# A change to a kernel

A Trainium2 kernel in raw Bass. Each change is traced through the code before it is run; then its result is given, and at the end why.

## The inputs

From the reference program:

~~~python
kernel_name = 'mk_cond_seq_d4_seqx_r8_7e983a'
~~~

The reference program's inputs, by name, type and shape:

~~~text
x: float32 [32, 32, 128]
itok_B_0_15: int32 [32]
itok_B_34_63: int32 [32]
fside_Bx16xSxS_0: float32 [32, 16, 32, 32]
itok_B_0_7: int32 [32]
condB_gatescore: float32 [32]
mask_Bx1xSxS_bk0: bool [32, 1, 32, 32]
L0_cond_down_W: float32 [32, 128]
L0_cond_down_b: float32 [32]
L0_cond_up_W: float32 [128, 32]
L0_cond_up_b: float32 [128]
L0_cond_expert_W: float32 [16, 32, 32]
L0_cond_expert_b: float32 [16, 32]
L0_cond_domain_emb: float32 [16, 32]
L0_cond_ln_gamma: float32 [128]
L0_cond_ln_beta: float32 [128]
L1_cond_W_ada: float32 [128, 256]
L1_cond_b_ada: float32 [256]
L1_cond_Wq: float32 [128, 128]
L1_cond_bq: float32 [128]
L1_cond_Wk: float32 [128, 128]
L1_cond_bk: float32 [128]
L1_cond_Wv: float32 [128, 128]
L1_cond_bv: float32 [128]
L1_cond_Wo: float32 [128, 128]
L1_cond_bo: float32 [128]
L1_cond_W1: float32 [128, 512]
L1_cond_b1: float32 [512]
L1_cond_W2: float32 [512, 128]
L1_cond_b2: float32 [128]
L1_cond_g2: float32 [128]
L1_cond_beta2: float32 [128]
L2_cond_Wi: float32 [8, 128, 512]
L2_cond_bi: float32 [8, 512]
L2_cond_Wo: float32 [8, 512, 128]
L2_cond_bo: float32 [8, 128]
L2_cond_gamma: float32 [8, 128]
L2_cond_beta: float32 [8, 128]
L3_cond_Wq: float32 [128, 128]
L3_cond_bq: float32 [128]
L3_cond_Wk: float32 [128, 128]
L3_cond_bk: float32 [128]
L3_cond_Wv: float32 [128, 128]
L3_cond_bv: float32 [128]
L3_cond_Wo: float32 [128, 128]
L3_cond_bo: float32 [128]
L3_cond_W1: float32 [128, 512]
L3_cond_b1: float32 [512]
L3_cond_W2: float32 [512, 128]
L3_cond_b2: float32 [128]
L3_cond_gamma1: float32 [128]
L3_cond_beta1: float32 [128]
L3_cond_gamma2: float32 [128]
L3_cond_beta2: float32 [128]
~~~

## The kernel

This version passes the check below. Parts that the changes do not touch are left out, as marked.

~~~python
import math
from contextlib import ExitStack
import concourse.bass as bass
from concourse import mybir
F32 = mybir.dt.float32
I32 = mybir.dt.int32
U8 = mybir.dt.uint8
ALU = mybir.AluOpType
ACT = mybir.ActivationFunctionType
AX = mybir.AxisListType
P = 128
B, S, D = 32, 32, 128
NB = P // S
NT = B // NB
H, DH = 16, 8
HG = 4
H4 = H // HG
A = 32
E0, E2 = 16, 8
FF = 512
C = FF // P
VW = H4 * DH + H4
SLOTS = 4
EPS = 1e-5
EPS2 = 1e-12
NEG = -1e30
TWO_PI = 2 * math.pi
PI_A = 6.28125
PI_B = 0.00193500518798828125
PI_C = TWO_PI - PI_A - PI_B
ROUND = 1.5 * 2.0**23
COLS = [
# ... lines 33 to 37 left out
COL = {}
_at = 0
for _n, _w in COLS:
    COL[_n] = (_at, _w)
    _at += _w
NCOL = _at
(C_DOWN_B, C_FREQ, C_PHASE, C_IOTA, C_BV1, C_G2, C_BETA2, C_BV3, C_G31, C_B31, C_G32, C_B32) = range(12)
C_B1_1, C_B1_3 = 12, 16
ROWS = ["g0", "be0", "bqkv1", "bk1", "bv1", "bo1", "b21", "bqkv3", "bk3", "bv3", "bo3", "b23"]
ROW = {n: i * D for i, n in enumerate(ROWS)}
NROW = len(ROWS) * D
STEPS = """
ada    sp   100/2300 -    ;
fs     sp   100/2500 -    ;
wl     sp   1500/8000 -   ;
down   pe   300  -    ;
gelu0  act  300  gelu ; down
expert pe   424  -    ; gelu0
# ... lines 56 to 68 left out
xbo1   pool 417  -    ; aff_b
mask1  pool 1100 -    ; fs
qkv1   pe   750  -    ; ev_b
qkvb1  dve  470  -    ; qkv1
vw1    sp   100/2300 - ; qkvb1
vr1    sp   100/2500 - ; vw1
qkt1   dve  335  -    ; qkvb1
qbd1   pool 1001 -    ; qkt1
kex1   dve  602  -    ; qkt1
# ... lines 78 to 99 left out
fo1    pe   1050 -    ; act1
res2   dve  202  -    ; fo1 xb21
tr_d   pe   134  -    ; res2
ev_d   act  158  -    ; tr_d
xbo2   pool 417  -    ; res2 wl
e1     pe   1200 -    ; ev_d wl
eve1   act  478  -    ; e1
et     pe   481  -    ; eve1
eb     dve  602  -    ; et
# ... lines 109 to 119 left out
ev_f   act  344  -    ; tr_f
xbo3   pool 417  -    ; aff_e
qkv3   pe   750  -    ; ev_f
qkvb3  dve  470  -    ; qkv3
vw3    sp   100/2300 - ; qkvb3
vr3    sp   100/2500 - ; vw3
qkt3   dve  335  -    ; qkvb3
qbd3   pool 1001 -    ; qkt3
kex3   dve  602  -    ; qkt3
# ... lines 129 to 150 left out
fo3    pe   1050 -    ; act3
res5   dve  202  -    ; fo3 xb23
gate   dve  263  -    ; res5
store  sp   100/2000 - ; gate
"""
STEP = {}
for _line in STEPS.strip().splitlines():
# ... lines 158 to 160 left out
    STEP[_name] = (_engine, _ns[0], _ns[-1] if len(_ns) > 1 else 0, _table, _deps.split())
DRAIN = {"down": "gelu0", "expert": "ebias", "up": "res0", "tr_b": "ev_b", "qkv1": "qkvb1", "sc1": "sb1",
# ... lines 163 to 166 left out
SLOT_USES = {
    "adav": [("ada", ["aff_b"])],
    "fm": [("fs", ["sb1"])],
    "wexp": [("wl", ["e2", "aff_e"])],
    "qkv": [("qkvb1", ["qkt1", "vw1"]), ("qkvb3", ["qkt3", "vw3"])],
    "vdram": [("vw1", ["vr1"]), ("vw3", ["vr3"])],
    "qkt": [("qkt1", ["qbd1", "kex1"]), ("qkt3", ["qbd3", "kex3"])],
    "qbd": [("qbd1", ["sc1"]), ("qbd3", ["sc3"])],
# ... lines 175 to 180 left out
    "cxt": [("evct1", ["wo1"]), ("evct3", ["wo3"])],
    "hg": [("act1", ["fo1"]), ("eb", ["e2"]), ("act3", ["fo3"])],
}
TRANSFERS = {"ada": 1, "fs": 1, "wl": 2 * NB, "vw1": 1, "vr1": H4, "vw3": 1, "vr3": H4}
BANKS = 8
SIGNAL = 60
TABLE_NS = 1300
TABLE_BIAS = 15000
TILE_NS = 2000
START_NS = 14000
def plan():
    succ = {n: [] for n in STEP}
    for n, (_, _, _, _, deps) in STEP.items():
        for d in deps:
            succ[d].append(n)
    tail = {}
    for n in reversed(list(STEP)):
        _, ns, land, _, _ = STEP[n]
        tail[n] = ns + land + SIGNAL + max([tail[m] for m in succ[n]], default=0)
    starts, ends = {}, {}
    for buf, uses in SLOT_USES.items():
        for writer, readers in uses:
            starts.setdefault(writer, []).append((buf, readers))
    rank = {(n, t): tail[n] - TILE_NS * t for n in STEP for t in range(NT)}
    end = {}
    owner = {}
    bank_of, previous, order = {}, {}, []
    left = {e: [(n, t) for n in STEP for t in range(NT) if STEP[n][0] == e] for e in
            ("pe", "dve", "act", "pool", "sp")}
    free = {e: START_NS for e in left}
    free["sp"] = 0
    table = None
    held_until = [0] * BANKS
    def freed(what):
        if what not in owner:
            return 0
        readers, t = owner[what]
        times = [end.get((r, t)) for r in readers]
        return None if None in times else max(times)
    while any(left.values()):
        best = None
        for e, steps in left.items():
            for n, t in steps:
                _, ns, land, tab, deps = STEP[n]
                at = free[e]
                times = [end.get((d, t)) for d in deps]
                if None in times:
                    continue
                at = max([at] + [x + SIGNAL for x in times])
                slots = [freed((buf, t % SLOTS)) for buf, _ in starts.get(n, [])]
                if None in slots:
                    continue
                at = max([at] + [x + SIGNAL for x in slots])
                bank = None
                if n in DRAIN:
                    others = [end.get((d, t)) for d in STEP[DRAIN[n]][4] if d != n]
                    if None in others:
                        continue
                    banks = [(freed(i), i) for i in range(BANKS)]
                    banks = [(x, i) for x, i in banks if x is not None]
                    if not banks:
                        continue
                    x, bank = min(banks)
                    at = max(at, x + SIGNAL)
                cost = ns
                score = at - rank[n, t] * 1e-3
                switch = e == "act" and tab != "-" and tab != table
                if switch:
                    cost += TABLE_NS
                key = (at + (TABLE_BIAS if switch else 0), -rank[n, t])
                if best is None or True:
                    cand = (e, n, t, at, cost, bank, switch)
                    best = best or []
                    best.append(cand)
        by_engine = {}
        for c in best:
            by_engine.setdefault(c[0], []).append(c)
        choice = None
        for e, cs in by_engine.items():
            first = min(c[3] for c in cs)
            ready = [c for c in cs if c[3] <= first + WINDOW.get(e, 0)]
            pick = max(ready, key=lambda c: rank[c[1], c[2]] - (TABLE_BIAS if c[6] else 0) - (c[3] - first))
            if choice is None or pick[3] < choice[3]:
                choice = pick
        e, n, t, at, cost, bank, switch = choice
        _, ns, land, tab, deps = STEP[n]
        left[e].remove((n, t))
        order.append((n, e, t))
        if e == "act" and tab != "-":
            table = tab
        free[e] = at + cost
        end[n, t] = at + cost + land
        before = []
        for buf, readers in starts.get(n, []):
            before.append(owner.get((buf, t % SLOTS), ([], 0)))
            owner[buf, t % SLOTS] = (readers, t)
        if bank is not None:
            before.append(owner.get(bank, ([], 0)))
            owner[bank] = ([DRAIN[n]], t)
            bank_of[n, t] = bank
        previous[n, t] = [(r, bt) for readers, bt in before for r in readers]
    return order, bank_of, previous, max(end.values())
WINDOW = {"act": 1500}
ORDER, BANK_OF, PREVIOUS, PLANNED_NS = plan()
def build(nc, a, out):
    ctx = ExitStack()
    with ctx:
        def sb(name, shape, dt=F32):
            return ctx.enter_context(nc.sbuf_tensor(name, shape, dt))
        def sem(name):
            return ctx.enter_context(nc.semaphore(name))
        vdram = a["vdram"]
        bank = [ctx.enter_context(nc.psum_tensor(f"bank{i}", [P, 512], F32)) for i in range(8)]
        tab = sb("tab", [P, NCOL])
        rows = sb("rows", [P, NROW])
        up33 = sb("up33", [A + 1, D])
        evec0 = sb("evec0", [E0 + 1, 2 * A])
        idx0 = sb("idx0", [E0 + 1, B], I32)
        idx1 = sb("idx1", [P, B], I32)
        idx2 = sb("idx2", [E2, B], I32)
        gate = sb("gate", [P, NT])
        mask_u8 = sb("mask_u8", [P, NT * S], U8)
        mask_add = sb("mask_add", [P, NT, S])
        def col(name, lo=0, n=None):
            at, w = COL[name]
            return tab[:, at + lo:at + lo + (w if n is None else n)]
        def cvec(i, parts=P):
            at = COL["cvec"][0] + i
            return tab[0:parts, at:at + 1]
        def row(name, n=D):
            return rows[:, ROW[name]:ROW[name] + n]
        ident = col("ident")
# ... lines 313 to 319 left out
        f2 = sb("f2", [E2, 4, B])
        eidx = sb("eidx", [1, B], I32)
# ... lines 322 to 330 left out
        xt = sb("xt", [P, NT, P])
# ... lines 332 to 338 left out
        selv = sb("selv", [P, SLOTS, 3 * D])
# ... lines 340 to 352 left out
        evec2 = cxt[0:E2].rearrange("p k q -> p (k q)")
        ada_b = cx[0:B, 0:2].rearrange("p k q -> p (k q)")
        wexp = sb("wexp", [P, SLOTS, NB, 2 * FF])
        done = {name: sem("done_" + name) for name in STEP if STEP[name][0] != "sp"}
        loaded = {n: sem("loaded_" + n) for n in
                  ("xt", "x", "tab0", "tab1", "tab3", "rows", "small0", "small1", "idx2", "evec2", "gate", "mask")}
        landed = {n: [sem(f"landed_{n}_{k}") for k in range(SLOTS)] for n in TRANSFERS}
        eidx_ready = sem("eidx_ready")
        oh0_ready = sem("oh0_ready")
        oh2_ready = sem("oh2_ready")
        angle_ready = sem("angle_ready")
        silu_ready = sem("silu_ready")
        wsel_mm = sem("wsel_mm")
        bias0_mm = sem("bias0_mm")
        wsel_ready = sem("wsel_ready")
# ... lines 368 to 372 left out
        dchain = sem("dve_chain")
        achain = sem("act_chain")
        pchain = sem("pool_chain")
        stored = sem("stored")
        def arrived(eng, name, t):
            eng.wait_ge(landed[name][t % SLOTS], 16 * TRANSFERS[name] * (t // SLOTS + 1))
        def reuse(eng, name, t):
            for reader, rt in PREVIOUS[name, t]:
                if reader in landed:
                    arrived(eng, reader, rt)
                else:
                    eng.wait_ge(done[reader], rt + 1)
        block = ctx.enter_context(nc.Block())
        @block.sync
        def _(sp):
            t1 = COL["wqkv1"][0]
            t3 = COL["wqkv3"][0]
            sp.dma_start(idx2[:], bass.AP(a["idx2"].tensor, 0, [[0, E2], [1, B]])).then_inc(loaded["idx2"], 16)
            sp.dma_start(idx0[:], bass.AP(a["idx0"].tensor, 0, [[0, E0 + 1], [1, B]])).then_inc(loaded["small0"], 16)
            sp.dma_start(tab[:, 0:t1], a["tab"][:, 0:t1]).then_inc(loaded["tab0"], 16)
            sp.dma_start(experts0, a["experts0"]).then_inc(loaded["small0"], 16)
            sp.dma_start(evec0[:], a["evec0"]).then_inc(loaded["small0"], 16)
            sp.dma_start(xt[:].rearrange("p t s -> p (t s)"), a["xt"]).then_inc(loaded["xt"], 16)
            sp.dma_start(up33[:], a["up33"]).then_inc(loaded["small0"], 16)
            sp.dma_start(x_in[:], a["x"].rearrange("t p d -> p t d")).then_inc(loaded["x"], 16)
            sp.dma_start(idx1[:], bass.AP(a["idx1"].tensor, 0, [[0, P], [1, B]])).then_inc(loaded["small1"], 16)
            sp.dma_start(ada_b, bass.AP(a["ada_b"].tensor, 0, [[0, B], [1, 2 * D]])).then_inc(loaded["small1"], 16)
            sp.dma_start(rows[:], bass.AP(a["rows"].tensor, 0, [[0, P], [1, NROW]])).then_inc(loaded["rows"], 16)
            sp.dma_start(tab[:, t1:t3], a["tab"][:, t1:t3]).then_inc(loaded["tab1"], 16)
            sp.dma_start(mask_u8[:], a["mask"]).then_inc(loaded["mask"], 16)
            sp.dma_start(evec2, a["evec2"]).then_inc(loaded["evec2"], 16)
            sp.dma_start(gate[:], a["gate"]).then_inc(loaded["gate"], 16)
            sp.dma_start(tab[:, t3:NCOL], a["tab"][:, t3:NCOL]).then_inc(loaded["tab3"], 16)
            for name, engine, t in ORDER:
                if engine != "sp":
                    continue
                k = t % SLOTS
                layer = name[-1]
                if name != "store":
                    reuse(sp, name, t)
                    sig = landed[name][k]
                if name == "ada":
                    if t == 0:
                        sp.wait_ge(emb_ready, 1)
                    for_tokens = emb[t * NB:(t + 1) * NB, None, :].broadcast_to([NB, S, 2 * D])
                    sp.dma_start(adav[:, k, :], for_tokens).then_inc(sig, 16)
                elif name == "fs":
                    sp.dma_start(fm[:, k].rearrange("p h k -> p (h k)"), a["fside"][t]).then_inc(sig, 16)
                elif name == "wl":
                    if t == 0:
                        sp.wait_ge(eidx_ready, 1)
                    for b in range(NB):
                        e = sp.value_load(eidx[0:1, t * NB + b:t * NB + b + 1], min_val=0, max_val=E2 - 1)
                        sp.dma_start(wexp[:, k, b, :],
                                     a["wexp"][bass.ds(e, 1), :, :].rearrange("o p n -> (o p) n")).then_inc(sig, 16)
                        sp.dma_start(selv[b * S:(b + 1) * S, k, :],
                                     a["eout2"][bass.ds(e, 1), :].broadcast_to([S, 3 * D])).then_inc(sig, 16)
                elif name in ("vw1", "vw3"):
                    sp.wait_ge(done["qkvb" + layer], t + 1)
                    sp.dma_start(vdram[k], qkv[:, k, 2 * D:3 * D]).then_inc(sig, 16)
                elif name in ("vr1", "vr3"):
                    arrived(sp, "vw" + layer, t)
                    for h in range(H4):
                        sp.dma_start(vrep[h * S:(h + 1) * S, k],
                                     vdram[k].rearrange("(b s) d -> s b d", b=NB)).then_inc(sig, 16)
                elif name == "store":
                    sp.wait_ge(done["gate"], t + 1)
                    sp.dma_start(out[t], nrm[:, t, :]).then_inc(stored, 16)
            sp.wait_ge(stored, 16 * NT)
        @block.tensor
        def _(pe):
            pe.wait_ge(loaded["small0"], 64)
            pe.wait_ge(oh0_ready, 1)
            for o in range(A):
                mm = pe.matmul(bank[3 + o // 16][0:A, (o % 16) * B:(o % 16 + 1) * B],
                               experts0[:, o * A:(o + 1) * A], oh0[:, 0, :], start=True, stop=True)
            mm.then_inc(wsel_mm, 1)
            pe.matmul(bank[5][0:A, 0:B], evec0[:, 0:A], oh0[:, 0, :], start=True, stop=False)
            pe.matmul(bank[5][0:A, 0:B], evec0[:, A:2 * A], oh0[:, 1, :], start=False, stop=True).then_inc(bias0_mm, 1)
            def once_emb():
                pe.wait_ge(silu_ready, 1)
                pe.wait_ge(loaded["tab0"], 16)
                pe.matmul(bank[6][0:B, 0:2 * D], silu_t[:], col("w_ada"), start=True, stop=True).then_inc(emb_mm, 1)
            def once_bi():
                pe.wait_ge(oh2_ready, 1)
                pe.wait_ge(loaded["evec2"], 16)
                for c in range(C):
                    mm = pe.matmul(bank[7][:, c * B:(c + 1) * B], evec2[:, c * P:(c + 1) * P], oh2[:],
                                   start=True, stop=True)
                mm.then_inc(bi_mm, 1)
# ... lines 463 to 465 left out
            pe.wait_ge(emb_ready, 1)
            pe.wait_ge(bi_ready, 1)
            pe.wait_ge(preset, 4)
            pe.wait_ge(loaded["xt"], 16)
            def transpose(dst, src):
                return pe.transpose(dst, src, ident)
            for name, engine, t in ORDER:
                if engine != "pe":
# ... lines 474 to 488 left out
                elif name in ("tr_b", "tr_d"):
                    pe.wait_ge(done["aff_b" if name == "tr_b" else "res2"], t + 1)
                    mm = transpose(ps[:, 0:P], res[:, t, :])
                elif name in ("tr_c", "tr_f", "tr_g"):
                    pe.wait_ge(done["norm_" + layer], t + 1)
                    mm = transpose(ps[:, 0:P], nrm[:, t, :])
                elif name in ("qkv1", "qkv3"):
                    pe.wait_ge(loaded["tab" + layer], 16)
                    pe.wait_ge(done["ev_b" if layer == "1" else "ev_f"], t + 1)
                    mm = pe.matmul(ps[:, 0:3 * D], xt[:, t, :], col("wqkv" + layer), start=True, stop=True)
                elif name in ("sc1", "sc3"):
# ... lines 500 to 523 left out
                elif name in ("ff1", "ff3"):
                    pe.wait_ge(done["ev_c" if layer == "1" else "ev_g"], t + 1)
                    for c in range(C):
                        mm = pe.matmul(ps[:, c * P:(c + 1) * P], col("w1" + layer, c * P, P), xt[:, t, :],
# ... lines 528 to 532 left out
                                       start=(c == 0), stop=(c == C - 1))
                elif name == "e1":
                    pe.wait_ge(done["ev_d"], t + 1)
                    arrived(pe, "wl", t)
                    for b in range(NB):
                        mm = pe.matmul(ps[b * S:(b + 1) * S, :], xt[:, t, b * S:(b + 1) * S],
                                       wexp[:, k, b, 0:FF], start=True, stop=True, tile_position=(0, b * S))
                elif name == "et":
                    pe.wait_ge(done["eve1"], t + 1)
# ... lines 542 to 552 left out
        def _(act):
            chain = [0]
            def link(ins):
                chain[0] += 1
                ins.then_inc(achain, 1)
                act.wait_ge(achain, chain[0])
            act.wait_ge(angle_ready, 1)
            link(act.activation(silu_t[:], ang[:, 0, :], ACT.Sin))
            act.activation(silu_t[:], silu_t[:], ACT.Silu).then_inc(silu_ready, 1)
            act.wait_ge(preset, 4)
            act.wait_ge(loaded["tab0"], 16)
            table = ["none"]
            for name, engine, t in ORDER:
                if engine != "act":
                    continue
                k = t % SLOTS
                layer = name[-1]
# ... lines 570 to 608 left out
                elif name == "eve1":
                    act.wait_ge(done["e1"], t + 1)
                    ins = act.activation(pt[:, k].rearrange("p c q -> p (c q)"), bank[BANK_OF["e1", t]][:], ACT.Copy)
                elif name == "gelu2":
# ... lines 613 to 617 left out
        def _(dve):
            chain = [0]
            def link(ins):
                chain[0] += 1
                ins.then_inc(dchain, 1)
                dve.wait_ge(dchain, chain[0])
            dve.memset(hid2[A:A + 1, :, :], 1.0).then_inc(preset, 1)
            dve.memset(eps[:, 0:1], EPS).then_inc(preset, 1)
            dve.memset(eps[:, 1:2], EPS2).then_inc(preset, 1)
            dve.wait_ge(loaded["idx2"], 16)
            link(dve.tensor_copy(f2[:, 0, :], idx2[:]))
            link(dve.tensor_scalar(f2[:, 1, :], f2[:, 0, :], 0.0, float(E2), ALU.is_lt, ALU.mult))
            link(dve.tensor_tensor(f2[:, 2, :], f2[:, 0, :], f2[:, 1, :], ALU.add))
            link(dve.tensor_scalar(f2[:, 3, :], f2[:, 2, :], 0.0, float(E2 - 1), ALU.max, ALU.min))
            dve.tensor_copy(eidx[:], f2[0:1, 3, :]).then_inc(eidx_ready, 1)
            dve.wait_ge(loaded["small0"], 64)
            dve.wait_ge(loaded["tab0"], 16)
            link(dve.tensor_copy(f0[:, 0, :], idx0[:]))
            link(dve.tensor_scalar(f0[:, 1, :], f0[:, 0, :], 0.0, float(E0 - 1), ALU.max, ALU.min))
            link(dve.tensor_tensor(f0[:, 2, :], f0[:, 0, :], f0[:, 1, :], ALU.not_equal))
            link(dve.tensor_scalar(f0[:, 3, :], f0[:, 2, :], float(E0 + 1), None, ALU.mult))
            link(dve.tensor_tensor(f0[:, 2, :], f0[:, 1, :], f0[:, 3, :], ALU.add))
            link(dve.tensor_scalar(f0[:, 3, :], f0[:, 2, :], float(E0), None, ALU.min))
            dve.tensor_scalar(oh0[:, 0, :], f0[:, 3, :], cvec(C_IOTA, E0 + 1), None, ALU.is_equal)
            dve.tensor_scalar(oh0[:, 1, :], f0[:, 1, :], cvec(C_IOTA, E0 + 1), None, ALU.is_equal).then_inc(oh0_ready, 1)
            dve.wait_ge(loaded["small1"], 32)
            link(dve.tensor_copy(ang[:, 0, :], idx1[:]))
            link(dve.tensor_scalar(ang[:, 1, :], ang[:, 0, :], 40.0, cvec(C_FREQ), ALU.mult, ALU.mult))
            link(dve.tensor_scalar(ang[:, 2, :], ang[:, 1, :], cvec(C_PHASE), 1.0 / TWO_PI, ALU.add, ALU.mult))
            link(dve.tensor_scalar(ang[:, 3, :], ang[:, 2, :], ROUND, ROUND, ALU.add, ALU.subtract))
            link(dve.scalar_tensor_tensor(ang[:, 0, :], ang[:, 3, :], -PI_A, ang[:, 1, :], ALU.mult, ALU.add))
            link(dve.scalar_tensor_tensor(ang[:, 1, :], ang[:, 3, :], -PI_B, ang[:, 0, :], ALU.mult, ALU.add))
            link(dve.scalar_tensor_tensor(ang[:, 2, :], ang[:, 3, :], -PI_C, ang[:, 1, :], ALU.mult, ALU.add))
            link(dve.tensor_scalar(ang[:, 1, :], ang[:, 2, :], cvec(C_PHASE), 3.1415925, ALU.add, ALU.min))
            dve.tensor_scalar(ang[:, 0, :], ang[:, 1, :], -3.1415925, None, ALU.max).then_inc(angle_ready, 1)
            dve.tensor_scalar(oh2[:], f2[:, 3, :], cvec(C_IOTA, E2), None, ALU.is_equal).then_inc(oh2_ready, 1)
            dve.wait_ge(wsel_mm, 1)
            for n in range(2):
                dve.tensor_copy(wsel[:, 16 * n:16 * n + 16, :].rearrange("a o b -> a (o b)"), bank[3 + n][0:A, :])
            dve.wait_ge(bias0_mm, 1)
            dve.tensor_copy(bias0[:], bank[5][0:A, 0:B]).then_inc(wsel_ready, 1)
            dve.wait_ge(emb_mm, 1)
            dve.tensor_tensor(emb[:], bank[6][0:B, 0:2 * D], ada_b, ALU.add).then_inc(dchain, 1)
            chain[0] += 1
            dve.wait_ge(dchain, chain[0])
            dve.tensor_scalar(emb[:, 0:D], emb[:, 0:D], 1.0, None, ALU.add).then_inc(emb_ready, 1)
            dve.wait_ge(bi_mm, 1)
            dve.tensor_copy(bi_sel[:].rearrange("p c b -> p (c b)"), bank[7][:, 0:C * B]).then_inc(bi_ready, 1)
            dve.wait_ge(wsel_ready, 1)
            dve.wait_ge(preset, 4)
            dve.wait_ge(loaded["x"], 16)
            dve.wait_ge(loaded["rows"], 16)
            dve.wait_ge(loaded["gate"], 16)
            prev_norm = {"a": "res0", "b": "aff_a", "c": "res1", "e": "res3", "f": "aff_e", "g": "res4"}
            for name, engine, t in ORDER:
# ... lines 673 to 754 left out
                elif name == "res3":
                    dve.wait_ge(done["e2"], t + 1)
                    dve.wait_ge(done["xbo2"], t + 1)
                    ins = dve.tensor_tensor(res[:, t, :], bank[BANK_OF["e2", t]][:, 0:D], resb[:, t, :], ALU.add)
                elif name == "res5":
# ... lines 760 to 768 left out
        def _(pool):
            chain = [0]
            def link(ins):
                chain[0] += 1
                ins.then_inc(pchain, 1)
                pool.wait_ge(pchain, chain[0])
            pool.wait_ge(loaded["tab0"], 16)
            pool.tensor_copy(
                vbd[:].rearrange("p k b g w -> p (k b g) w")[:, :, H4 * DH:VW],
                col("seq_mask")[:, None, :].broadcast_to([P, SLOTS * NB * HG, H4])).then_inc(preset, 1)
            pool.wait_ge(loaded["mask"], 16)
            link(pool.tensor_scalar(mask_add[:].rearrange("p t k -> p (t k)"), mask_u8[:], NEG, None, ALU.mult))
            pool.wait_ge(loaded["rows"], 16)
            for name, engine, t in ORDER:
                if engine != "pool":
                    continue
                k = t % SLOTS
                layer = name[-1]
                reuse(pool, name, t)
                if name == "aff_a":
                    pool.wait_ge(done["norm_a"], t + 1)
                    link(pool.tensor_tensor(res[:, t, :], nrm[:, t, :], row("g0"), ALU.mult))
                    ins = pool.tensor_tensor(res[:, t, :], res[:, t, :], row("be0"), ALU.add)
                elif name == "aff_e":
                    pool.wait_ge(done["norm_e"], t + 1)
                    link(pool.tensor_tensor(res[:, t, :], nrm[:, t, :], selv[:, k, D:2 * D], ALU.mult))
                    link(pool.tensor_tensor(res[:, t, :], res[:, t, :], selv[:, k, 2 * D:3 * D], ALU.add))
                    ins = pool.tensor_copy(x_in[:, t, :], res[:, t, :])
                elif name in ("xbo1", "xbo3"):
                    pool.wait_ge(done["aff_b" if layer == "1" else "aff_e"], t + 1)
                    ins = pool.tensor_tensor(resb[:, t, :], res[:, t, :], row("bo" + layer), ALU.add)
                elif name == "mask1":
                    arrived(pool, "fs", t)
                    ins = pool.tensor_tensor(fm[:, k], fm[:, k], mask_add[:, t, None, :].broadcast_to([P, H, S]),
                                             ALU.add)
                elif name in ("qbd1", "qbd3"):
                    pool.wait_ge(done["qkt" + layer], t + 1)
                    at = COL["cvec"][0] + 20
                    ins = pool.tensor_tensor(qbd[:, k], qkt[:, k, 0, :, None, :].broadcast_to([P, HG, NB, S]),
                                             tab[:, None, at:at + NB, None].broadcast_to([P, HG, NB, S]), ALU.mult)
                elif name in ("sub1", "sub3"):
                    pool.wait_ge(done["mx" + layer], t + 1)
                    ins = pool.tensor_tensor(sc[:, k], sc[:, k], mx[:, t, :, None].broadcast_to([P, H, S]),
                                             ALU.subtract)
                elif name == "xb21":
                    pool.wait_ge(done["res1"], t + 1)
                    ins = pool.tensor_tensor(resb[:, t, :], res[:, t, :], row("b21"), ALU.add)
                elif name == "xbo2":
                    pool.wait_ge(done["res2"], t + 1)
                    arrived(pool, "wl", t)
                    ins = pool.tensor_tensor(resb[:, t, :], res[:, t, :], selv[:, k, 0:D], ALU.add)
                elif name == "xb23":
                    pool.wait_ge(done["res4"], t + 1)
                    link(pool.tensor_tensor(resb[:, t, :], res[:, t, :], row("b23"), ALU.add))
                    ins = pool.tensor_tensor(resb[:, t, :], resb[:, t, :], x_in[:, t, :], ALU.subtract)
                ins.then_inc(done[name], 1)
def kernel(**inputs):
# ... lines 826 to 830 left out
    f = np.float32
    def cols(a):
        return np.ascontiguousarray(a.reshape(-1, P).T)
    def chunks(w):
        return w.reshape(C, P, -1).transpose(1, 0, 2).reshape(P, -1)
    p = np.arange(P)
    cvec = np.zeros((P, 32), f)
# ... lines 838 to 851 left out
    parts = {
        "ident": np.eye(P, dtype=f), "down_wt": v["L0_cond_down_W"].T, "seq_mask": seq_mask,
        "head_mask": ((p[:, None] % S) // DH == np.arange(H4)[None, :]).astype(f), "cvec": cvec,
        "w_ada": v["L1_cond_W_ada"],
        "causal": np.where(np.arange(S)[None, :] <= (p % S)[:, None], 0.0, NEG).astype(f),
    }
# ... lines 858 to 861 left out
    tab = np.concatenate([parts[n] for n, _ in COLS], 1)
    rows = np.concatenate([v[n] for n in (
        "L0_cond_ln_gamma", "L0_cond_ln_beta", "L1_cond_bq", "L1_cond_bk", "L1_cond_bv", "L1_cond_bo", "L1_cond_b2",
        "L3_cond_bq", "L3_cond_bk", "L3_cond_bv", "L3_cond_bo", "L3_cond_b2")])
    experts0 = np.concatenate([v["L0_cond_expert_W"].reshape(E0, A * A), np.eye(A, dtype=f).reshape(1, A * A)])
    evec0 = np.concatenate([np.concatenate([v["L0_cond_expert_b"], v["L0_cond_domain_emb"]], 1),
                            np.zeros((1, 2 * A), f)])
# ... lines 869 to 886 left out
    for name, x in laid.items():
        x = np.ascontiguousarray(x)
        arrays[f"in_{name}"] = x
        aps[name] = nc.dram_tensor(f"in_{name}", x.shape, _mybir.dt.from_np(x.dtype), kind="ExternalInput").ap()
    out = nc.dram_tensor("out_0", (NT, P, D), _mybir.dt.float32, kind="ExternalOutput").ap()
    aps["vdram"] = nc.dram_tensor("vdram", (SLOTS, P, D), _mybir.dt.float32, kind="Internal").ap()
# ... lines 893 to 896 left out
~~~

## The check

Each version is built for the chip and then run in the instruction-level simulator with its race detector on. The run must end, and the outputs must be finite and agree with the reference within bounds. A version can fail by a data race, a semaphore race, a deadlock, NaN or inf, wrong values, a read of memory that it has not written, or a refusal by the build. The simulator fills memory that was never written with NaN and refuses most reads of bytes that still belong to an earlier tile. The race detector takes semaphore waits and drains, with what follows from them, as order. Queue order serves between TensorE's matmuls and transposes, except in the row-tile case below; on another engine it does not order a compute instruction's write after an earlier compute instruction's read, whatever the distance. It also counts as data races, when nothing orders them, two engines on one PSUM bank and 32-partition quadrant, reads included; two matmuls from different row tiles of one tiling mode into one bank and quadrant; and two Pool instructions in which different Q7 cores both read or both write the same 16 partitions, the cores being counted from each operand's start partition. A wait on an engine's compute instruction covers its earlier compute instructions. Most reads of SBUF or PSUM bytes last written under another tensor's name are refused, padding included.

## Change 1, to the kernel above

~~~diff
--- before.py
+++ after.py
@@ -47,9 +47,12 @@
 ROW = {n: i * D for i, n in enumerate(ROWS)}
 NROW = len(ROWS) * D
 STEPS = """
-ada    sp   100/2300 -    ;
-fs     sp   100/2500 -    ;
-wl     sp   1500/8000 -   ;
+ada    sp   100/600 -    ;
+fs     sp   100/1000 -    ;
+wl0    sp   500/2100 -    ; wl2@-1
+wl1    sp   500/2100 -    ; wl3@-1
+wl2    sp   500/2100 -    ; wl0
+wl3    sp   500/2100 -    ; wl1
 down   pe   300  -    ;
 gelu0  act  300  gelu ; down
 expert pe   424  -    ; gelu0
@@ -70,8 +73,8 @@
 mask1  pool 1100 -    ; fs
 qkv1   pe   750  -    ; ev_b
 qkvb1  dve  470  -    ; qkv1
-vw1    sp   100/2300 - ; qkvb1
-vr1    sp   100/2500 - ; vw1
+vw1    sp   100/300  -    ; qkvb1
+vr1    sp   400/1200 -    ; vw1
 qkt1   dve  335  -    ; qkvb1
 qbd1   pool 1001 -    ; qkt1
 kex1   dve  602  -    ; qkt1
@@ -101,8 +104,8 @@
 res2   dve  202  -    ; fo1 xb21
 tr_d   pe   134  -    ; res2
 ev_d   act  158  -    ; tr_d
-xbo2   pool 417  -    ; res2 wl
-e1     pe   1200 -    ; ev_d wl
+xbo2   pool 417  -    ; res2 wl2 wl3
+e1     pe   1200 -    ; ev_d wl2 wl3
 eve1   act  478  -    ; e1
 et     pe   481  -    ; eve1
 eb     dve  602  -    ; et
@@ -121,8 +124,8 @@
 xbo3   pool 417  -    ; aff_e
 qkv3   pe   750  -    ; ev_f
 qkvb3  dve  470  -    ; qkv3
-vw3    sp   100/2300 - ; qkvb3
-vr3    sp   100/2500 - ; vw3
+vw3    sp   100/300  -    ; qkvb3
+vr3    sp   400/1200 -    ; vw3
 qkt3   dve  335  -    ; qkvb3
 qbd3   pool 1001 -    ; qkt3
 kex3   dve  602  -    ; qkt3
@@ -151,7 +154,7 @@
 fo3    pe   1050 -    ; act3
 res5   dve  202  -    ; fo3 xb23
 gate   dve  263  -    ; res5
-store  sp   100/2000 - ; gate
+store  sp   100/300  -    ; gate
 """
 STEP = {}
 for _line in STEPS.strip().splitlines():
@@ -167,7 +170,8 @@
 SLOT_USES = {
     "adav": [("ada", ["aff_b"])],
     "fm": [("fs", ["sb1"])],
-    "wexp": [("wl", ["e2", "aff_e"])],
+    "wexp02": [("wl0", ["e2", "aff_e"])],
+    "wexp13": [("wl1", ["e2", "aff_e"])],
     "qkv": [("qkvb1", ["qkt1", "vw1"]), ("qkvb3", ["qkt3", "vw3"])],
     "vdram": [("vw1", ["vr1"]), ("vw3", ["vr3"])],
     "qkt": [("qkt1", ["qbd1", "kex1"]), ("qkt3", ["qbd3", "kex3"])],
@@ -181,36 +185,38 @@
     "cxt": [("evct1", ["wo1"]), ("evct3", ["wo3"])],
     "hg": [("act1", ["fo1"]), ("eb", ["e2"]), ("act3", ["fo3"])],
 }
-TRANSFERS = {"ada": 1, "fs": 1, "wl": 2 * NB, "vw1": 1, "vr1": H4, "vw3": 1, "vr3": H4}
+TRANSFERS = {"ada": 1, "fs": 1,  "vw1": 1, "vr1": H4, "vw3": 1, "vr3": H4}
 BANKS = 8
 SIGNAL = 60
+DMA_NS = 2000
 TABLE_NS = 1300
 TABLE_BIAS = 15000
 TILE_NS = 2000
-START_NS = 14000
+START_NS = 11000
 def plan():
     succ = {n: [] for n in STEP}
     for n, (_, _, _, _, deps) in STEP.items():
         for d in deps:
-            succ[d].append(n)
+            if "@" not in d:
+                succ[d].append(n)
     tail = {}
     for n in reversed(list(STEP)):
         _, ns, land, _, _ = STEP[n]
         tail[n] = ns + land + SIGNAL + max([tail[m] for m in succ[n]], default=0)
-    starts, ends = {}, {}
+    starts = {}
     for buf, uses in SLOT_USES.items():
         for writer, readers in uses:
             starts.setdefault(writer, []).append((buf, readers))
     rank = {(n, t): tail[n] - TILE_NS * t for n in STEP for t in range(NT)}
     end = {}
     owner = {}
-    bank_of, previous, order = {}, {}, []
+    bank_of, previous, started, order = {}, {}, {}, []
     left = {e: [(n, t) for n in STEP for t in range(NT) if STEP[n][0] == e] for e in
             ("pe", "dve", "act", "pool", "sp")}
     free = {e: START_NS for e in left}
     free["sp"] = 0
     table = None
-    held_until = [0] * BANKS
+    dma_free = 0
     def freed(what):
         if what not in owner:
             return 0
@@ -218,58 +224,48 @@
         times = [end.get((r, t)) for r in readers]
         return None if None in times else max(times)
     while any(left.values()):
-        best = None
+        choice = None
         for e, steps in left.items():
+            able, seen = [], set()
             for n, t in steps:
+                if n in seen:
+                    continue
+                seen.add(n)
                 _, ns, land, tab, deps = STEP[n]
-                at = free[e]
-                times = [end.get((d, t)) for d in deps]
-                if None in times:
-                    continue
-                at = max([at] + [x + SIGNAL for x in times])
-                slots = [freed((buf, t % SLOTS)) for buf, _ in starts.get(n, [])]
-                if None in slots:
-                    continue
-                at = max([at] + [x + SIGNAL for x in slots])
+                inputs = [end.get((d, t)) for d in deps if "@" not in d]
+                inputs += [end.get((d[:-3], t - 1)) for d in deps if "@" in d and t > 0]
+                freed_at = [freed((buf, t % SLOTS)) for buf, _ in starts.get(n, [])]
                 bank = None
                 if n in DRAIN:
-                    others = [end.get((d, t)) for d in STEP[DRAIN[n]][4] if d != n]
-                    if None in others:
+                    inputs += [end.get((d, t)) for d in STEP[DRAIN[n]][4] if d != n]
+                    open_banks = [(x, i) for i, x in enumerate(map(freed, range(BANKS))) if x is not None]
+                    if not open_banks:
                         continue
-                    banks = [(freed(i), i) for i in range(BANKS)]
-                    banks = [(x, i) for x, i in banks if x is not None]
-                    if not banks:
-                        continue
-                    x, bank = min(banks)
-                    at = max(at, x + SIGNAL)
-                cost = ns
-                score = at - rank[n, t] * 1e-3
-                switch = e == "act" and tab != "-" and tab != table
-                if switch:
-                    cost += TABLE_NS
-                key = (at + (TABLE_BIAS if switch else 0), -rank[n, t])
-                if best is None or True:
-                    cand = (e, n, t, at, cost, bank, switch)
-                    best = best or []
-                    best.append(cand)
-        by_engine = {}
-        for c in best:
-            by_engine.setdefault(c[0], []).append(c)
-        choice = None
-        for e, cs in by_engine.items():
-            first = min(c[3] for c in cs)
-            ready = [c for c in cs if c[3] <= first + WINDOW.get(e, 0)]
-            pick = max(ready, key=lambda c: rank[c[1], c[2]] - (TABLE_BIAS if c[6] else 0) - (c[3] - first))
-            if choice is None or pick[3] < choice[3]:
-                choice = pick
-        e, n, t, at, cost, bank, switch = choice
-        _, ns, land, tab, deps = STEP[n]
+                    x, bank = min(open_banks)
+                    freed_at.append(x)
+                if None in inputs or None in freed_at:
+                    continue
+                at = max([free[e]] + [x + SIGNAL for x in inputs + freed_at])
+                able.append((at, n, t, bank, e == "act" and tab not in ("-", table)))
+            if not able:
+                continue
+            first = min(c[0] for c in able)
+            pick = max((c for c in able if c[0] <= first + WINDOW.get(e, 0)),
+                       key=lambda c: rank[c[1], c[2]] - TABLE_BIAS * c[4] - (c[0] - first))
+            if choice is None or pick[0] < choice[1][0]:
+                choice = e, pick
+        e, (at, n, t, bank, switch) = choice
+        _, ns, land, tab, _ = STEP[n]
         left[e].remove((n, t))
         order.append((n, e, t))
         if e == "act" and tab != "-":
             table = tab
-        free[e] = at + cost
-        end[n, t] = at + cost + land
+        free[e] = at + ns + TABLE_NS * switch
+        end[n, t] = free[e]
+        if land:
+            dma_free = max(dma_free, free[e]) + land
+            end[n, t] = dma_free + DMA_NS
+        started[n, t] = at
         before = []
         for buf, readers in starts.get(n, []):
             before.append(owner.get((buf, t % SLOTS), ([], 0)))
@@ -279,9 +275,9 @@
             owner[bank] = ([DRAIN[n]], t)
             bank_of[n, t] = bank
         previous[n, t] = [(r, bt) for readers, bt in before for r in readers]
-    return order, bank_of, previous, max(end.values())
+    return order, bank_of, previous, started
 WINDOW = {"act": 1500}
-ORDER, BANK_OF, PREVIOUS, PLANNED_NS = plan()
+ORDER, BANK_OF, PREVIOUS, PLANNED = plan()
 def build(nc, a, out):
     ctx = ExitStack()
     with ctx:
@@ -355,9 +351,11 @@
         wexp = sb("wexp", [P, SLOTS, NB, 2 * FF])
         done = {name: sem("done_" + name) for name in STEP if STEP[name][0] != "sp"}
         loaded = {n: sem("loaded_" + n) for n in
-                  ("xt", "x", "tab0", "tab1", "tab3", "rows", "small0", "small1", "idx2", "evec2", "gate", "mask")}
+                  ("xt", "x", "cvec", "tab0", "tab1", "tab3", "rows", "small0", "idx0", "idx1", "idx2", "up33", "ada_b", "evec2",
+                   "gate", "mask")}
         landed = {n: [sem(f"landed_{n}_{k}") for k in range(SLOTS)] for n in TRANSFERS}
         eidx_ready = sem("eidx_ready")
+        wl_landed = [sem("wl_even_landed"), sem("wl_odd_landed")]
         oh0_ready = sem("oh0_ready")
         oh2_ready = sem("oh2_ready")
         angle_ready = sem("angle_ready")
@@ -375,10 +373,14 @@
         pchain = sem("pool_chain")
         stored = sem("stored")
         def arrived(eng, name, t):
+            if name.startswith("wl"):
+                piece = t * NB + int(name[-1])
+                eng.wait_ge(wl_landed[piece % 2], 32 * (piece // 2 + 1))
+                return
             eng.wait_ge(landed[name][t % SLOTS], 16 * TRANSFERS[name] * (t // SLOTS + 1))
         def reuse(eng, name, t):
             for reader, rt in PREVIOUS[name, t]:
-                if reader in landed:
+                if STEP[reader][0] == "sp":
                     arrived(eng, reader, rt)
                 else:
                     eng.wait_ge(done[reader], rt + 1)
@@ -387,16 +389,13 @@
         def _(sp):
             t1 = COL["wqkv1"][0]
             t3 = COL["wqkv3"][0]
-            sp.dma_start(idx2[:], bass.AP(a["idx2"].tensor, 0, [[0, E2], [1, B]])).then_inc(loaded["idx2"], 16)
-            sp.dma_start(idx0[:], bass.AP(a["idx0"].tensor, 0, [[0, E0 + 1], [1, B]])).then_inc(loaded["small0"], 16)
-            sp.dma_start(tab[:, 0:t1], a["tab"][:, 0:t1]).then_inc(loaded["tab0"], 16)
+            at = COL["cvec"][0]
+            sp.dma_start(tab[:, at:at + 32], a["tab"][:, at:at + 32]).then_inc(loaded["cvec"], 16)
             sp.dma_start(experts0, a["experts0"]).then_inc(loaded["small0"], 16)
-            sp.dma_start(evec0[:], a["evec0"]).then_inc(loaded["small0"], 16)
             sp.dma_start(xt[:].rearrange("p t s -> p (t s)"), a["xt"]).then_inc(loaded["xt"], 16)
-            sp.dma_start(up33[:], a["up33"]).then_inc(loaded["small0"], 16)
+            sp.dma_start(tab[:, 0:at], a["tab"][:, 0:at]).then_inc(loaded["tab0"], 16)
+            sp.dma_start(tab[:, at + 32:t1], a["tab"][:, at + 32:t1]).then_inc(loaded["tab0"], 16)
             sp.dma_start(x_in[:], a["x"].rearrange("t p d -> p t d")).then_inc(loaded["x"], 16)
-            sp.dma_start(idx1[:], bass.AP(a["idx1"].tensor, 0, [[0, P], [1, B]])).then_inc(loaded["small1"], 16)
-            sp.dma_start(ada_b, bass.AP(a["ada_b"].tensor, 0, [[0, B], [1, 2 * D]])).then_inc(loaded["small1"], 16)
             sp.dma_start(rows[:], bass.AP(a["rows"].tensor, 0, [[0, P], [1, NROW]])).then_inc(loaded["rows"], 16)
             sp.dma_start(tab[:, t1:t3], a["tab"][:, t1:t3]).then_inc(loaded["tab1"], 16)
             sp.dma_start(mask_u8[:], a["mask"]).then_inc(loaded["mask"], 16)
@@ -410,7 +409,7 @@
                 layer = name[-1]
                 if name != "store":
                     reuse(sp, name, t)
-                    sig = landed[name][k]
+                    sig = landed[name][k] if name in landed else wl_landed[int(name[-1]) % 2]
                 if name == "ada":
                     if t == 0:
                         sp.wait_ge(emb_ready, 1)
@@ -418,15 +417,19 @@
                     sp.dma_start(adav[:, k, :], for_tokens).then_inc(sig, 16)
                 elif name == "fs":
                     sp.dma_start(fm[:, k].rearrange("p h k -> p (h k)"), a["fside"][t]).then_inc(sig, 16)
-                elif name == "wl":
-                    if t == 0:
+                elif name in ("wl0", "wl1", "wl2", "wl3"):
+                    b = int(name[-1])
+                    if t == 0 and b < 2:
                         sp.wait_ge(eidx_ready, 1)
-                    for b in range(NB):
-                        e = sp.value_load(eidx[0:1, t * NB + b:t * NB + b + 1], min_val=0, max_val=E2 - 1)
-                        sp.dma_start(wexp[:, k, b, :],
-                                     a["wexp"][bass.ds(e, 1), :, :].rearrange("o p n -> (o p) n")).then_inc(sig, 16)
-                        sp.dma_start(selv[b * S:(b + 1) * S, k, :],
-                                     a["eout2"][bass.ds(e, 1), :].broadcast_to([S, 3 * D])).then_inc(sig, 16)
+                    if b > 1:
+                        arrived(sp, f"wl{b - 2}", t)
+                    elif t > 0:
+                        arrived(sp, f"wl{b + 2}", t - 1)
+                    e = sp.value_load(eidx[0:1, t * NB + b:t * NB + b + 1], min_val=0, max_val=E2 - 1)
+                    sp.dma_start(wexp[:, k, b, :],
+                                 a["wexp"][bass.ds(e, 1), :, :].rearrange("o p n -> (o p) n")).then_inc(sig, 16)
+                    sp.dma_start(selv[b * S:(b + 1) * S, k, :],
+                                 a["eout2"][bass.ds(e, 1), :].broadcast_to([S, 3 * D])).then_inc(sig, 16)
                 elif name in ("vw1", "vw3"):
                     sp.wait_ge(done["qkvb" + layer], t + 1)
                     sp.dma_start(vdram[k], qkv[:, k, 2 * D:3 * D]).then_inc(sig, 16)
@@ -441,7 +444,7 @@
             sp.wait_ge(stored, 16 * NT)
         @block.tensor
         def _(pe):
-            pe.wait_ge(loaded["small0"], 64)
+            pe.wait_ge(loaded["small0"], 32)
             pe.wait_ge(oh0_ready, 1)
             for o in range(A):
                 mm = pe.matmul(bank[3 + o // 16][0:A, (o % 16) * B:(o % 16 + 1) * B],
@@ -451,7 +454,7 @@
             pe.matmul(bank[5][0:A, 0:B], evec0[:, A:2 * A], oh0[:, 1, :], start=False, stop=True).then_inc(bias0_mm, 1)
             def once_emb():
                 pe.wait_ge(silu_ready, 1)
-                pe.wait_ge(loaded["tab0"], 16)
+                pe.wait_ge(loaded["tab0"], 32)
                 pe.matmul(bank[6][0:B, 0:2 * D], silu_t[:], col("w_ada"), start=True, stop=True).then_inc(emb_mm, 1)
             def once_bi():
                 pe.wait_ge(oh2_ready, 1)
@@ -466,6 +469,7 @@
             pe.wait_ge(emb_ready, 1)
             pe.wait_ge(bi_ready, 1)
             pe.wait_ge(preset, 4)
+            pe.wait_ge(loaded["up33"], 16)
             pe.wait_ge(loaded["xt"], 16)
             def transpose(dst, src):
                 return pe.transpose(dst, src, ident)
@@ -533,7 +537,8 @@
                                        start=(c == 0), stop=(c == C - 1))
                 elif name == "e1":
                     pe.wait_ge(done["ev_d"], t + 1)
-                    arrived(pe, "wl", t)
+                    arrived(pe, "wl2", t)
+                    arrived(pe, "wl3", t)
                     for b in range(NB):
                         mm = pe.matmul(ps[b * S:(b + 1) * S, :], xt[:, t, b * S:(b + 1) * S],
                                        wexp[:, k, b, 0:FF], start=True, stop=True, tile_position=(0, b * S))
@@ -556,11 +561,19 @@
                 chain[0] += 1
                 ins.then_inc(achain, 1)
                 act.wait_ge(achain, chain[0])
+            def spread(name, parts, n):
+                return bass.AP(a[name].tensor, 0, [[0, parts], [1, n]])
+            act.dma_start(idx0[:], spread("idx0", E0 + 1, B)).then_inc(loaded["idx0"], 16)
+            act.dma_start(idx1[:], spread("idx1", P, B)).then_inc(loaded["idx1"], 16)
+            act.dma_start(evec0[:], a["evec0"]).then_inc(loaded["small0"], 16)
+            act.dma_start(idx2[:], spread("idx2", E2, B)).then_inc(loaded["idx2"], 16)
+            act.dma_start(up33[:], a["up33"]).then_inc(loaded["up33"], 16)
+            act.dma_start(ada_b, spread("ada_b", B, 2 * D)).then_inc(loaded["ada_b"], 16)
             act.wait_ge(angle_ready, 1)
             link(act.activation(silu_t[:], ang[:, 0, :], ACT.Sin))
             act.activation(silu_t[:], silu_t[:], ACT.Silu).then_inc(silu_ready, 1)
             act.wait_ge(preset, 4)
-            act.wait_ge(loaded["tab0"], 16)
+            act.wait_ge(loaded["tab0"], 32)
             table = ["none"]
             for name, engine, t in ORDER:
                 if engine != "act":
@@ -624,14 +637,8 @@
             dve.memset(hid2[A:A + 1, :, :], 1.0).then_inc(preset, 1)
             dve.memset(eps[:, 0:1], EPS).then_inc(preset, 1)
             dve.memset(eps[:, 1:2], EPS2).then_inc(preset, 1)
-            dve.wait_ge(loaded["idx2"], 16)
-            link(dve.tensor_copy(f2[:, 0, :], idx2[:]))
-            link(dve.tensor_scalar(f2[:, 1, :], f2[:, 0, :], 0.0, float(E2), ALU.is_lt, ALU.mult))
-            link(dve.tensor_tensor(f2[:, 2, :], f2[:, 0, :], f2[:, 1, :], ALU.add))
-            link(dve.tensor_scalar(f2[:, 3, :], f2[:, 2, :], 0.0, float(E2 - 1), ALU.max, ALU.min))
-            dve.tensor_copy(eidx[:], f2[0:1, 3, :]).then_inc(eidx_ready, 1)
-            dve.wait_ge(loaded["small0"], 64)
-            dve.wait_ge(loaded["tab0"], 16)
+            dve.wait_ge(loaded["idx0"], 16)
+            dve.wait_ge(loaded["cvec"], 16)
             link(dve.tensor_copy(f0[:, 0, :], idx0[:]))
             link(dve.tensor_scalar(f0[:, 1, :], f0[:, 0, :], 0.0, float(E0 - 1), ALU.max, ALU.min))
             link(dve.tensor_tensor(f0[:, 2, :], f0[:, 0, :], f0[:, 1, :], ALU.not_equal))
@@ -640,7 +647,7 @@
             link(dve.tensor_scalar(f0[:, 3, :], f0[:, 2, :], float(E0), None, ALU.min))
             dve.tensor_scalar(oh0[:, 0, :], f0[:, 3, :], cvec(C_IOTA, E0 + 1), None, ALU.is_equal)
             dve.tensor_scalar(oh0[:, 1, :], f0[:, 1, :], cvec(C_IOTA, E0 + 1), None, ALU.is_equal).then_inc(oh0_ready, 1)
-            dve.wait_ge(loaded["small1"], 32)
+            dve.wait_ge(loaded["idx1"], 16)
             link(dve.tensor_copy(ang[:, 0, :], idx1[:]))
             link(dve.tensor_scalar(ang[:, 1, :], ang[:, 0, :], 40.0, cvec(C_FREQ), ALU.mult, ALU.mult))
             link(dve.tensor_scalar(ang[:, 2, :], ang[:, 1, :], cvec(C_PHASE), 1.0 / TWO_PI, ALU.add, ALU.mult))
@@ -650,6 +657,12 @@
             link(dve.scalar_tensor_tensor(ang[:, 2, :], ang[:, 3, :], -PI_C, ang[:, 1, :], ALU.mult, ALU.add))
             link(dve.tensor_scalar(ang[:, 1, :], ang[:, 2, :], cvec(C_PHASE), 3.1415925, ALU.add, ALU.min))
             dve.tensor_scalar(ang[:, 0, :], ang[:, 1, :], -3.1415925, None, ALU.max).then_inc(angle_ready, 1)
+            dve.wait_ge(loaded["idx2"], 16)
+            link(dve.tensor_copy(f2[:, 0, :], idx2[:]))
+            link(dve.tensor_scalar(f2[:, 1, :], f2[:, 0, :], 0.0, float(E2), ALU.is_lt, ALU.mult))
+            link(dve.tensor_tensor(f2[:, 2, :], f2[:, 0, :], f2[:, 1, :], ALU.add))
+            link(dve.tensor_scalar(f2[:, 3, :], f2[:, 2, :], 0.0, float(E2 - 1), ALU.max, ALU.min))
+            dve.tensor_copy(eidx[:], f2[0:1, 3, :]).then_inc(eidx_ready, 1)
             dve.tensor_scalar(oh2[:], f2[:, 3, :], cvec(C_IOTA, E2), None, ALU.is_equal).then_inc(oh2_ready, 1)
             dve.wait_ge(wsel_mm, 1)
             for n in range(2):
@@ -657,6 +670,7 @@
             dve.wait_ge(bias0_mm, 1)
             dve.tensor_copy(bias0[:], bank[5][0:A, 0:B]).then_inc(wsel_ready, 1)
             dve.wait_ge(emb_mm, 1)
+            dve.wait_ge(loaded["ada_b"], 16)
             dve.tensor_tensor(emb[:], bank[6][0:B, 0:2 * D], ada_b, ALU.add).then_inc(dchain, 1)
             chain[0] += 1
             dve.wait_ge(dchain, chain[0])
@@ -772,7 +786,7 @@
                 chain[0] += 1
                 ins.then_inc(pchain, 1)
                 pool.wait_ge(pchain, chain[0])
-            pool.wait_ge(loaded["tab0"], 16)
+            pool.wait_ge(loaded["tab0"], 32)
             pool.tensor_copy(
                 vbd[:].rearrange("p k b g w -> p (k b g) w")[:, :, H4 * DH:VW],
                 col("seq_mask")[:, None, :].broadcast_to([P, SLOTS * NB * HG, H4])).then_inc(preset, 1)
@@ -815,7 +829,8 @@
                     ins = pool.tensor_tensor(resb[:, t, :], res[:, t, :], row("b21"), ALU.add)
                 elif name == "xbo2":
                     pool.wait_ge(done["res2"], t + 1)
-                    arrived(pool, "wl", t)
+                    arrived(pool, "wl2", t)
+                    arrived(pool, "wl3", t)
                     ins = pool.tensor_tensor(resb[:, t, :], res[:, t, :], selv[:, k, 0:D], ALU.add)
                 elif name == "xb23":
                     pool.wait_ge(done["res4"], t + 1)
~~~

### Trace

1. The hunks, in order.
 - STEPS: `wl` is split into `wl0`..`wl3`; two of them carry `@-1` dependencies; sp costs change.
 - SLOT_USES: `wexp` becomes `wexp02` and `wexp13`. TRANSFERS loses `wl`.
 - `plan()`: `@` handling, one candidate tile per step name, a DMA clock, and a new return value `started`.
 - Semaphores: `loaded` gains cvec, idx0, idx1, up33, ada_b and loses small1; `wl_landed` is a pair; `arrived` and `reuse` change.
 - sp: `tab` loads in pieces; six small loads leave the queue; the wl body changes.
 - PE: small0 32, tab0 32, up33 16, and waits for wl2 and wl3.
 - ACT: six DMAs and tab0 32.
 - DVE: the index block moves down; waits become idx0, cvec, idx1, ada_b.
 - Pool: tab0 32, and waits for wl2 and wl3.

2. STEPS and plan. Can `"wl2@-1"` break the planner? `d[:-3]` gives `wl2`, looked up at `t - 1` and only for t > 0. `succ` skips names with `@`, so no key error arises. `tail` goes in reverse, and the unskipped successors of `wl0` (`wl2`) stand later in the list. The three parsing lines are left out; the dependencies are stored by a split, and `@-1` contains no space.

3. Does `seen` change the tile order? `left` lists tiles ascending per name, and only the first remaining one is a candidate. So tiles of one step are always issued 0,1,...,7, which is what `done[reader] >= rt + 1` needs. Every candidate needs its inputs and freed slots to have an `end`, so every planned wait points to an earlier entry of ORDER. Engine streams that follow ORDER then cannot form a cycle through these waits. Whether the planner could get stuck with `choice` None depends partly on left-out STEPS and DRAIN lines. A bank is still taken only when the drain's other inputs have ended, and nothing printed shows a dead end.

4. The semaphore pair. Pieces are `t*4 + b`. Even: wl0 t0 is piece 0, target 32; wl2 t0 is piece 2, target 64; wl0 t1 is piece 4, target 96; wl2 t7 is piece 30, target 512. Odd: wl1 t0 piece 1 gives 32, wl3 t0 piece 3 gives 64, wl3 t7 piece 31 gives 512. Each piece issues two DMAs of 16, so 32 matches.

5. Can a wait be met by the wrong piece's increments? The Trainium skill's DMA page warns that two DMAs in flight on one semaphore can fill each other's count. Here `if b > 1: arrived(sp, f"wl{b - 2}", t)` and `elif t > 0: arrived(sp, f"wl{b + 2}", t - 1)` make sp wait for the full previous value before the next piece of that parity. At t=1, wl0 waits for 64 on the even semaphore before issuing. ORDER keeps the chain wl0 t, wl2 t, wl0 t+1, because each is a planned dependency. Within a piece only the total of 32 more is waited for. So a value of 64 can mean only pieces 0 and 2 complete. No ambiguity remains.

6. Consumers. e1 waits for wl2 and wl3 at 32·(2t+2), which covers all four pieces of the tile; wl0 and wl1 are included by the cumulative count. xbo2 waits likewise. aff_e reads `selv` after xbo2's tile data through its dependency chain, and e2 follows e1 on PE. The reads are covered.

7. Slot reuse of `wexp` and `selv`. wl0 and wl1 at t=4 call `reuse` for e2 and aff_e of tile 0. wl2 and wl3 have an empty PREVIOUS list; are they unguarded? wl2 t waits for wl0 t, which sp issued only after the e2 and aff_e waits; wl3 follows wl1 the same way. aff_e's completion covers xbo2's earlier read. Closed by those `arrived` lines. `reuse` now selects by `STEP[reader][0] == "sp"`; the printed sp readers are vw and vr, all in `landed`.

8. eidx. `if t == 0 and b < 2: sp.wait_ge(eidx_ready, 1)` precedes the first loads; wl2 and wl3 come later on sp. The DVE block that makes eidx now waits only for idx2, which ACT loads before any ACT wait. DVE's order is oh0, angle, eidx, oh2; none of these needs sp's loop, so ada's `emb_ready` wait on sp cannot block them. Each f2 step is linked, and `oh2` still reads f2 after the link.

9. The split tab load. Ranges are [0, at), [at, at+32) and [at+32, t1); cvec is 32 wide by `np.zeros((P, 32), f)`, so they are disjoint and complete if cvec lies before `wqkv1`; the COLS lines are left out, but the old tab0 wait guarding cvec agrees. tab0 takes two increments, and all printed waits ask for 32.

10. Who lost a tab wait? DVE now waits for cvec alone. Its early block reads only `cvec(...)` from tab. Before its loop it waits for `preset` 4: three DVE memsets plus Pool's copy, and Pool waited for tab0 32 first, so ident, masks and the rest are covered. Conversely, ACT, PE and Pool wait for tab0 but not cvec. ACT waits `angle_ready`, which follows DVE's cvec wait. Pool's qbd reads columns at+20 on, after `done["qkt"...]` from DVE. PE also waits `emb_ready` from DVE. Covered by transitivity.

11. Small loads. small0 now has experts0 from sp and evec0 from ACT: 32, the value PE waits for. idx0 and idx1 have their own waits before `tensor_copy`. up33 is waited for by PE before its loop. ada_b is waited for just before the `emb` add. No printed user of small1 remains. ada_b still lives under `cx` and evec2 under `cxt`, with unchanged names; loop writers follow emb_ready and, for evec2, bi_ready. Does dropping DVE's small0 wait expose the storage behind experts0? DVE later waits `wsel_mm`, which PE raises after its small0 wait and reads, so this closes.

12. Legality. ACT issues plain DMAs with no cast, which the Trainium skill's DMA page allows on the HWDGE path. DMA counts per queue are small. Semaphores: loaded 12 to 16, landed 28 to 24, plus two; a net growth of two. `PLANNED` replaces `PLANNED_NS`, with no printed reader.

13. Weighing. The riskiest new access is wl2/wl3 writing a reused `wexp`/`selv` slot while counting on a shared semaphore; `arrived(sp, f"wl{b - 2}", t)` orders both. The next riskiest is DVE's use of tab without its tab0 wait, closed by `preset` 4. Remaining doubt lies in the re-planned order with hidden steps. The forecast is a pass.

Verdict before the run: it passes the check (chance of passing: 82 in 100).

### Result

The version passed the check.

## Why change 1 passed

A near version failed with a data race:

~~~text
RaceCondition: Single-core race (core 0)
WRITE(selv) without proper synchronization with prior op READ(selv) which is Pool instruction #56, but this WRITE is only synchronized with Pool instructions through #47. The current op is SDMA packets on HWDGE queue of SP (qSPDynamicHW) engines 0,1,2,3,4,5,6,7,8,9,10,11,12,13,14,15 (#97 on engine 0).
Prior Instruction I-3886 :  PL TensorTensor wait:S[wl_odd_landed]>=64 out=[dt.float32@resb_set:[[1024, 128], [1, 128]]] in=[dt.float32@res_set:[[1024, 128], [1, 128]], dt.float32@selv_set:[[1536, 128], [1, 128]]] op=AluOpType.add  update:S[done_xbo2]++1
[cut]
~~~

From that version to this one:

~~~diff
--- before.py
+++ after.py
@@ -171,5 +171,6 @@
     "adav": [("ada", ["aff_b"])],
     "fm": [("fs", ["sb1"])],
-    "wexp": [("wl0", ["e2", "aff_e"])],
+    "wexp02": [("wl0", ["e2", "aff_e"])],
+    "wexp13": [("wl1", ["e2", "aff_e"])],
     "qkv": [("qkvb1", ["qkt1", "vw1"]), ("qkvb3", ["qkt3", "vw3"])],
     "vdram": [("vw1", ["vr1"]), ("vw3", ["vr3"])],
~~~

The easiest place to break is refilling a `wexp`/`selv` slot. Slots repeat after SLOTS = 4 tiles, so tile 4's pieces overwrite tile 0's. The even and odd pieces are separate chains: `wl1` at tile 4 waits on `wl3` of tile 3, not on `wl0`.

What keeps it right is `"wexp13": [("wl1", ["e2", "aff_e"])]` beside `"wexp02"`. Through `reuse(sp, name, t)`, each chain's first piece waits for `e2` and `aff_e` of the previous owner. `wl2` and `wl3` follow through `arrived(sp, f"wl{b - 2}", t)`. `aff_e` covers `xbo2`: it follows `norm_e`, then `res3`, which waits for `done["xbo2"]`. The checker's stated rule that a wait on an engine's compute instruction covers its earlier compute instructions completes this.

The near version listed only `wl0`. Its message names a WRITE of `selv` by SP's DMA queue against Pool #56, which updates `done_xbo2` after `wl_odd_landed>=64`. On the odd semaphore 64 is piece 3, so this is `xbo2` of tile 0. The writer was ordered only through Pool #47. The message does not name the writing piece; likely it is `wl1` of tile 4, issued before `wl0` of tile 4 had made sp wait. The deciding rule, that a write must be ordered after an earlier read, comes from the message; the slot waits come from the code. Nothing here was run on a chip.

The trace in hindsight. The forecast was right. Step 7 decided it: `wl0` and `wl1` at t=4 each call `reuse` for `e2` and `aff_e` of tile 0, and the other two pieces inherit that order. Step 13 credits the later `arrived` line and does not name the `wexp13` entry, although step 7 relies on it.

Step 8, "now waits only for idx2", is false: on DVE that block also stands after the waits for `idx0`, `cvec` and `idx1`. ACT or sp starts all of those loads before its first wait, so the conclusion holds.

Step 9 rested on the left-out COLS lines, and steps 2, 3 and 13 left the parsing, hidden STEPS and DRAIN lines open. The pass settles these for this build: the plan completes and no race or deadlock was reported.

To carry over. When one slot's loader is split into independently chained pieces, check that the first piece of every chain waits for the slot's old readers, because a wait in one chain need not precede the other chain's writes.
